# Two transformer layers: attention, gated FFN, gated linear attention, routed experts

A Trainium2 kernel in Tile, and a series of changes to it. Each change is traced through the code, then its result is given.

`xs` keeps all 32 token tiles in SBUF, and `attention`, `ffn0`, `gla` and `moe` add their results to it in turn. In `attention`, 16 sets are processed: the generator `maxima` runs ahead and finds each query's largest score, `place` and `turn` put the negated maxima into `mT`, and the main loop adds `mT` to the scores on PE and exponentiates them on ACT into `pr`. `weighted` accumulates the products of `pr` and the augmented values in `oacc` over eight chunks, and `finish` evacuates `oacc` and queues normalization, projection and the residual. Side work waits in the deques `after` and `ahead` and is issued mostly by `others()`, at most one PSUM-bank user per call. `manual_schedule` keeps PE in code order, while Tile derives the semaphores and the slot waits.

## The inputs

The reference program's inputs, by name, type and shape:

~~~text
L0_attn_x: float32 [4, 1024, 128]
L0_attn_wq: float32 [128, 128]
L0_attn_bq: float32 [128]
L0_attn_wk: float32 [128, 128]
L0_attn_bk: float32 [128]
L0_attn_wv: float32 [128, 128]
L0_attn_bv: float32 [128]
L0_attn_wo: float32 [128, 128]
L0_attn_bo: float32 [128]
L0_attn_gamma: float32 [128]
L0_attn_beta: float32 [128]
L0_ffn_w1_w: float32 [512, 128]
L0_ffn_w1_s: float32 [512]
L0_ffn_w2_w: float32 [512, 128]
L0_ffn_w2_s: float32 [512]
L0_ffn_h1_w: float32 [512, 512]
L0_ffn_h1_s: float32 [512]
L0_ffn_h2_w: float32 [512, 512]
L0_ffn_h2_s: float32 [512]
L0_ffn_w3_w: float32 [128, 512]
L0_ffn_w3_s: float32 [128]
L1_attn_Wq: float32 [128, 128]
L1_attn_Wk: float32 [128, 128]
L1_attn_Wv: float32 [128, 128]
L1_attn_Wg: float32 [128, 128]
L1_attn_Wgk1: float32 [128, 16]
L1_attn_Wgk2: float32 [16, 128]
L1_attn_bgk2: float32 [128]
L1_attn_g_norm_w: float32 [16]
L1_attn_Wo: float32 [128, 128]
L1_ffn_W1: float32 [128, 32]
L1_ffn_b1: float32 [32]
L1_ffn_W2: float32 [32, 8]
L1_ffn_b2: float32 [8]
L1_ffn_Wa: float32 [8, 128, 512]
L1_ffn_Wb: float32 [8, 512, 128]
~~~

## The kernel

This version passes the check below.

~~~python
import math
from collections import deque
from contextlib import ExitStack
import concourse.bass as bass
import concourse.tile as tile
from concourse import mybir
from concourse.masks import make_identity
F32 = mybir.dt.float32
F32R = mybir.dt.float32r
I32 = mybir.dt.int32
AF = mybir.ActivationFunctionType
ALU = mybir.AluOpType
AX = mybir.AxisListType
PSUM = bass.MemoryType.PSUM
P = 128
B, S, E = 4, 1024, 128
NT = B * S // P
TPB = S // P
EPS = 1e-5
class Block:
    def __init__(self, ctx: ExitStack, tc: tile.TileContext, ins, out):
        self.tc, self.nc, self.ins, self.out = tc, tc.nc, ins, out
        nc = self.nc
        self.const = ctx.enter_context(tc.tile_pool(name="const", bufs=1))
        self.xs = self.ctile([P, NT, E], "xs")
        self.ident = self.ctile([P, P], "ident")
        make_identity(nc, self.ident)
        self.mhalf = self.ctile([P, 16], "mhalf")
        nc.gpsimd.memset(self.mhalf, -0.5)
    def ctile(self, shape, name, dtype=F32):
        return self.const.tile(shape, dtype, name=name, tag=name)
    def load_x(self, x):
        src = x.rearrange("b s e -> (b s) e").rearrange("(n p) e -> p n e", p=P)
        h = TPB // 2
        for n in range(0, NT, h):
            self.nc.sync.dma_start(self.xs[:, n : n + h, :], src[:, n : n + h, :])
    def row_bcast(self, src, name):
        t = self.ctile([P, src.shape[0]], name)
        self.nc.sync.dma_start(t, src.partition_broadcast(P))
        return t
    def load(self, src, name):
        t = self.ctile(list(src.shape), name)
        self.nc.sync.dma_start(t, src)
        return t
    def load_later_weights(self):
        nc, ins = self.nc, self.ins
        self.ffn0_w, self.ffn0_s = {}, {}
        for name in ("w1", "w2", "h1", "h2", "w3"):
            w = ins[f"L0_ffn_{name}_w"]
            self.ffn0_w[name] = t = self.ctile([P, w.shape[0] // P, w.shape[1]], f"{name}_nat")
            nc.sync.dma_start(t, w.rearrange("(c p) i -> p c i", p=P))
            with nc.allow_non_contiguous_dma(reason="at most 512 words"):
                self.ffn0_s[name] = self.load(
                    ins[f"L0_ffn_{name}_s"].rearrange("(c p) -> p c", p=P), f"{name}_s"
                )
        self.gla_w = {
            name: self.load(ins[f"L1_attn_{name}"], f"g{name}")
            for name in ("Wq", "Wk", "Wv", "Wg", "Wgk1", "Wgk2")
        }
        heads = 8
        wo = ins["L1_attn_Wo"].rearrange("(h j) e -> j h e", h=heads)
        self.gla_w["Wo"] = t = self.ctile([P, E], "gWo")
        for j in range(wo.shape[0]):
            nc.sync.dma_start(t[j * heads : (j + 1) * heads, :], wo[j])
        self.gla_w["bgk2"] = self.load(ins["L1_attn_bgk2"].unsqueeze(1), "gbgk2")
        self.gla_w["g_norm_w"] = self.row_bcast(ins["L1_attn_g_norm_w"], "gg_norm_w")
        self.moe_w = {
            "W1": self.load(ins["L1_ffn_W1"], "mW1"),
            "b1": self.load(ins["L1_ffn_b1"].unsqueeze(1), "mb1"),
            "W2": self.load(ins["L1_ffn_W2"], "mW2"),
            "b2": self.row_bcast(ins["L1_ffn_b2"], "mb2"),
        }
    def norm_stats(self, pool, src, n):
        nc = self.nc
        st = pool.tile([P, n, 6], F32, name="ln_st", tag=f"ln_st{n}")
        mv = pool.tile([P, n, 2], F32, name="ln_mv", tag=f"ln_mv{n}")
        rs = pool.tile([P, n], F32, name="ln_rs", tag=f"ln_rs{n}")
        for i in range(n):
            nc.vector.bn_stats(st[:, i, :], src[:, i, :])
        for i in range(n):
            nc.vector.bn_aggr(mv[:, i, :], st[:, i, :])
        nc.vector.tensor_scalar(rs, mv[:, :, 1], EPS, None, ALU.add)
        nc.gpsimd.tensor_tensor(rs, rs, self.mhalf[:, :n], ALU.pow)
        return mv, rs
    def norm_apply(self, dst, src, mv, rs, i):
        self.nc.vector.tensor_scalar(
            dst, src, mv[:, i, 0:1], rs[:, i : i + 1], ALU.subtract, ALU.mult
        )
    def attention(self):
        tc, nc, ins, xs, ident = self.tc, self.nc, self.ins, self.xs, self.ident
        NC, D, T = 16, 8, 64
        NSET = 2
        NT2 = 4
        KH = 512
        scale = 1.0 / math.sqrt(D)
        with ExitStack() as ctx:
            cp = ctx.enter_context(tc.tile_pool(name="a_const", bufs=1))
            batchp = ctx.enter_context(tc.tile_pool(name="a_batch", bufs=2))
            work = ctx.enter_context(tc.tile_pool(name="a_work", bufs=2))
            expp = ctx.enter_context(tc.tile_pool(name="a_exp", bufs=5))
            ps_big = ctx.enter_context(tc.tile_pool(name="a_psb", bufs=3, space=PSUM))
            ps_acc = ctx.enter_context(tc.tile_pool(name="a_psa", bufs=1, space=PSUM))
            ps_misc = ctx.enter_context(tc.tile_pool(name="a_psm", bufs=1, space=PSUM))
            def ct(shape, name, dtype=F32):
                return cp.tile(shape, dtype, name=name, tag=name)
            wpad = {}
            for key in ("wq", "wk"):
                nat = ct([P, NC, D], f"{key}_nat")
                nc.sync.dma_start(nat, ins[f"L0_attn_{key}"].rearrange("i (c d) -> i c d", d=D))
                wp = ct([P, NC, 4, D], f"{key}_pad")
                nc.vector.tensor_copy(wp, nat.unsqueeze(2).to_broadcast([P, NC, 4, D]))
                wpad[key] = wp.rearrange("p c r d -> p c (r d)")
            b4 = {"wq": ct([P, NC], "bq4"), "wk": ct([P, NC], "bk4")}
            for key, bkey in (("wq", "bq"), ("wk", "bk")):
                src = ins[f"L0_attn_{bkey}"].rearrange("(c d) -> d c", d=D)
                with nc.allow_non_contiguous_dma(reason="128 words"):
                    for j in range(16):
                        nc.scalar.dma_start(b4[key][D * j : D * j + D, :], src)
            take, sign = {}, {}
            for key, m in (("wq", D), ("wk", 2 * D)):
                take[key], sign[key] = ct([P, 1], f"{key}_take"), ct([P, 1], f"{key}_sign")
                nc.vector.tensor_reduce(
                    take[key],
                    ident.rearrange("p (g h m) -> p g h m", h=2, m=m)[:, :, 1, :],
                    AX.XY,
                    ALU.add,
                )
                nc.vector.tensor_scalar(sign[key], take[key], -2.0, 1.0, ALU.mult, ALU.add)
            ones = ct([P, P], "a_ones", F32R)
            nc.vector.tensor_scalar(ones, ident, 0.0, 1.0, ALU.mult, ALU.add)
            wv = ct([P, 8, 2, D], "wv")
            nc.sync.dma_start(
                wv, ins["L0_attn_wv"].rearrange("i (h l d) -> i h l d", l=2, d=D)
            )
            wo = ct([P, E], "wo")
            nc.sync.dma_start(wo, ins["L0_attn_wo"])
            bvb = ct([P, 8, D], "bvb")
            bsrc = ins["L0_attn_bv"].rearrange("(h l d) -> l h d", l=2, d=D)
            for cl in range(2):
                nc.scalar.dma_start(
                    bvb[cl * T : (cl + 1) * T], bsrc[cl].partition_broadcast(T)
                )
            bo_b, gamma_b, beta_b = (
                self.row_bcast(ins[f"L0_attn_{k}"], f"{k}_b") for k in ("bo", "gamma", "beta")
            )
            self.load_later_weights()
            vaug = [ct([P, 8, 8, 32], f"vaug{i}") for i in range(2)]
            mxpad = [ct([P, 4, P], f"mxpad{i}") for i in range(2)]
            for t in vaug:
                nc.gpsimd.memset(t, 1.0)
            for t in mxpad:
                nc.gpsimd.memset(t, 0.0)
            def misc():
                return ps_misc.tile([P, 512], F32, name="misc", tag="misc")
            def prepare(hf):
                bt = {}
                for key in ("q", "k"):
                    bt[key] = batchp.tile([P, NSET, NC, T], F32R, name=f"{key}{hf}", tag=key)
                bt["v"] = vaug[hf % 2]
                bt["xnb"] = batchp.tile([P, NT2, E], F32, name=f"xnb{hf}", tag="xnb")
                xn = batchp.tile([P, NT2, E], F32, name=f"xn{hf}", tag="xn", bufs=1)
                xnT = batchp.tile([P, NT2 * P], F32, name=f"xnT{hf}", tag="xnT", bufs=1)
                x_h = xs[:, hf * NT2 : (hf + 1) * NT2, :]
                got = {}
                def stats():
                    got["ln"] = self.norm_stats(work, x_h, NT2)
                def apply():
                    for n in range(NT2):
                        self.norm_apply(xn[:, n, :], x_h[:, n, :], *got["ln"], n)
                    nc.gpsimd.tensor_tensor(
                        bt["xnb"], xn, bo_b.unsqueeze(1).to_broadcast([P, NT2, E]), ALU.add
                    )
                def turn():
                    ps = misc()
                    for n in range(NT2):
                        nc.tensor.transpose(ps[:, n * P : (n + 1) * P], xn[:, n, :], ident)
                    nc.scalar.copy(xnT, ps)
                def project(key, c0):
                    ps = misc()
                    ps3 = ps.rearrange("p (c n) -> p c n", c=4)
                    xj = xnT.rearrange("p (i j t) -> p j i t", j=4, t=T)
                    for cc in range(4):
                        for j in range(4):
                            nc.tensor.matmul(
                                ps3[32 * j : 32 * j + 32, cc, :],
                                wpad[key][:, c0 + cc, :],
                                xj[:, j],
                                start=True,
                                stop=True,
                            )
                    raw = work.tile([P, 4, NSET, T], F32, name="raw", tag="raw")
                    nc.vector.tensor_tensor(
                        raw,
                        ps3.rearrange("p c (i t) -> p c i t", t=T),
                        b4[key][:, c0 : c0 + 4].unsqueeze(2).unsqueeze(3)
                        .to_broadcast([P, 4, NSET, T]),
                        ALU.add,
                    )
                    hi = work.tile([P, 4, NSET, T], F32R, name="hi", tag="hi")
                    nc.vector.tensor_scalar(hi, raw, sign[key], None, ALU.mult)
                    nc.gpsimd.tensor_scalar(raw, raw, take[key], None, ALU.mult)
                    nc.gpsimd.tensor_tensor(
                        bt[key[1]][:, :, c0 : c0 + 4, :].rearrange("p i c t -> p c i t"),
                        hi.bitcast(F32),
                        raw,
                        ALU.add,
                    )
                def values():
                    ps = misc()
                    ps3 = ps.rearrange("p (g n) -> p g n", g=8)
                    for g in range(8):
                        for cl in range(2):
                            nc.tensor.matmul(
                                ps3[cl * T : (cl + 1) * T, g, :],
                                xnT[:, g * T : (g + 1) * T],
                                wv[:, :, cl, :],
                                start=True,
                                stop=True,
                            )
                    nc.vector.tensor_tensor(
                        bt["v"][:, :, :, 0:D],
                        ps3.rearrange("p g (c d) -> p g c d", d=D),
                        bvb.unsqueeze(1).to_broadcast([P, 8, 8, D]),
                        ALU.add,
                    )
                todo = [(0, stats), (0, apply), (1, turn)]
                for k in ("wq", "wk"):
                    todo += [(1, lambda k=k, c=c: project(k, c)) for c in range(0, NC, 4)]
                todo += [(1, values)]
                return bt, todo
            def maxima(s, bt, i):
                mTs[s] = mT = work.tile([P, NC * T], F32R, name="mT", tag="mT")
                qf = bt["q"][:, i].rearrange("p c t -> p (c t)")
                kf = bt["k"][:, i].rearrange("p c t -> p (c t)")
                nm = work.tile([P, 2, 8, 4], F32, name="nm", tag="nm")
                def step(n, jp):
                    ch, kh = n // 2, n % 2
                    ps = ps_big.tile([P, 2, KH], F32, name="mx", tag="big")
                    for jj in range(2):
                        j = 2 * jp + jj
                        nc.tensor.matmul(
                            ps[:, jj, :],
                            qf[32 * j : 32 * j + 32, ch * P : (ch + 1) * P],
                            kf[32 * j : 32 * j + 32, kh * KH : (kh + 1) * KH],
                            start=True,
                            stop=True,
                        )
                    nc.vector.tensor_reduce(
                        nm[:, kh, ch, 2 * jp : 2 * jp + 2], ps, AX.X, ALU.max, negate=True
                    )
                def place(h):
                    mp = mxpad[h]
                    def turn():
                        ps = misc()
                        for c in range(4):
                            nc.tensor.transpose(ps[:, c * P : (c + 1) * P], mp[:, c, :], ident)
                        nc.scalar.copy(mT[:, h * KH : (h + 1) * KH], ps)
                    sl = slice(4 * h, 4 * h + 4)
                    least = work.tile([P, 4, 4], F32, name="least", tag="least")
                    nc.vector.tensor_tensor(least, nm[:, 0, sl, :], nm[:, 1, sl, :], ALU.min)
                    hi = work.tile([P, 4, 4], F32R, name="mhi", tag="mhi")
                    nc.vector.tensor_copy(hi, least)
                    mp4 = mp.rearrange("p c (j r) -> p c j r", r=32)
                    nc.gpsimd.tensor_copy(mp4[:, :, :, 0], hi.bitcast(F32))
                    nc.gpsimd.tensor_tensor(
                        mp4[:, :, :, 1], least, hi.bitcast(F32), ALU.subtract
                    )
                    after.append((1, turn))
                for n in range(16):
                    for jp in (1, 0):
                        step(n, jp)
                        if n % 8 == 7 and jp == 0:
                            after.append((0, lambda h=n // 8: place(h)))
                        yield
            def finish(hf, i, qh, oacc, ctok, xnb):
                got = {}
                def evacuate():
                    got["o"] = work.tile([P, KH], F32, name="o", tag="o", bufs=1)
                    nc.scalar.copy(got["o"], oacc)
                def normalize():
                    ps = misc()
                    for c in range(4):
                        nc.tensor.transpose(
                            ps[:, c * P : (c + 1) * P], got["o"][:, c * P : (c + 1) * P], ident
                        )
                    ps4 = ps.rearrange("p (c j r) -> p c j r", c=4, r=32)
                    rc = work.tile([P, 4, 4], F32, name="rc", tag="rc")
                    nc.vector.reciprocal(rc, ps4[:, :, :, D])
                    cv = ctok.rearrange("p h (q c l d) -> p q l c h d", q=2, l=2, d=D)
                    for cl in range(2):
                        rows = slice(cl * T, (cl + 1) * T)
                        for jl in range(2):
                            nc.vector.tensor_tensor(
                                cv[jl * T : (jl + 1) * T, qh, cl],
                                ps4[rows, :, jl::2, 0:D],
                                rc[rows, :, jl::2].unsqueeze(3).to_broadcast([T, 4, 2, D]),
                                ALU.mult,
                            )
                def project():
                    ps = misc()
                    for h in range(2):
                        nc.tensor.transpose(ps[:, h * P : (h + 1) * P], ctok[:, h, :], ident)
                    ctxT = work.tile([P, 2 * P], F32, name="ctxT", tag="ctxT")
                    nc.scalar.copy(ctxT, ps[:, : 2 * P])
                    got["cT"] = ctxT
                def output():
                    ps = misc()
                    for h in range(2):
                        nc.tensor.matmul(
                            ps[:, h * E : (h + 1) * E],
                            got["cT"][:, h * P : (h + 1) * P],
                            wo,
                            start=True,
                            stop=True,
                        )
                    y = work.tile([P, 2, E], F32, name="y", tag="y")
                    nc.vector.tensor_tensor(
                        y,
                        ps[:, : 2 * E].rearrange("p (h e) -> p h e", h=2),
                        xnb[:, 2 * i : 2 * i + 2, :],
                        ALU.add,
                    )
                    got["y"] = y
                    got["ln"] = self.norm_stats(work, y, 2)
                def residual():
                    y = got["y"]
                    z = work.tile([P, 2, E], F32, name="z", tag="z")
                    for h in range(2):
                        self.norm_apply(z[:, h, :], y[:, h, :], *got["ln"], h)
                    n0 = hf * NT2 + 2 * i
                    xt = xs[:, n0 : n0 + 2, :]
                    def row(t):
                        return t.unsqueeze(1).to_broadcast([P, 2, E])
                    nc.gpsimd.tensor_tensor(z, z, row(gamma_b), ALU.mult)
                    nc.gpsimd.tensor_tensor(z, z, row(beta_b), ALU.add)
                    nc.gpsimd.tensor_tensor(xt, xt, z, ALU.add)
                evacuate()
                after.append((1, normalize))
                if qh:
                    after.extend([(1, project), (1, output), (0, residual)])
            def weighted(pend):
                for j in range(4):
                    nc.tensor.matmul(
                        pend["oacc"][32 * j : 32 * j + 32, :],
                        pend["v"][:, j, pend["ch"], :],
                        pend["p"][j // 2][:, j % 2, :],
                        start=pend["ch"] == 0,
                        stop=pend["ch"] == 7,
                    )
                if pend["ch"] == 7:
                    pend["finish"]()
            n_half = NT // NT2
            sets = [(hf, i) for hf in range(n_half) for i in range(NSET)]
            after = deque()
            ahead = deque()
            mTs = {}
            halves = {}
            LEAD = 10
            def all_maxima():
                for s, (hf, i) in enumerate(sets):
                    while i == 0 and ahead:
                        ahead.popleft()[1]()
                    yield from maxima(s, halves[hf], i)
            halves[0], todo = prepare(0)
            for _, f in todo:
                f()
            follow = all_maxima()
            manual = tc.manual_schedule(engines={mybir.EngineType.PE})
            manual.__enter__()
            for _ in range(LEAD):
                for jp in range(2):
                    next(follow)
                while after:
                    after.popleft()[1]()
            def others():
                for queue in (after, ahead):
                    if queue:
                        banks, f = queue.popleft()
                        f()
                        if banks:
                            return
            pend = None
            for s, (hf, i) in enumerate(sets):
                cur = halves[hf]
                if i == 0 and hf + 1 < n_half:
                    halves[hf + 1], todo = prepare(hf + 1)
                    ahead.extend(todo)
                qf = cur["q"][:, i].rearrange("p c t -> p (c t)")
                kf = cur["k"][:, i].rearrange("p c t -> p (c t)")
                ctok = work.tile([P, 2, E], F32, name="ctok", tag="ctok")
                for qh in range(2):
                    oacc = ps_acc.tile([P, KH], F32, name="oacc", tag="oacc")
                    for ch in range(8):
                        mT = mTs[s]
                        pt = []
                        for jp in range(2):
                            if jp and pend:
                                weighted(pend)
                            ps = ps_big.tile([P, 2, KH], F32, name="sc", tag="big")
                            for jj in range(2):
                                rows = slice(32 * (2 * jp + jj), 32 * (2 * jp + jj) + 32)
                                nc.tensor.matmul(
                                    ps[:, jj, :],
                                    kf[rows, ch * P : (ch + 1) * P],
                                    qf[rows, qh * KH : (qh + 1) * KH],
                                    start=True,
                                    stop=False,
                                )
                            for jj in range(2):
                                rows = slice(32 * (2 * jp + jj), 32 * (2 * jp + jj) + 32)
                                nc.tensor.matmul(
                                    ps[:, jj, :],
                                    ones[rows, :],
                                    mT[rows, qh * KH : (qh + 1) * KH],
                                    start=False,
                                    stop=True,
                                )
                            pr = expp.tile([P, 2, KH], F32, name="pr", tag="pr")
                            nc.scalar.activation(pr, ps, AF.Exp, scale=scale)
                            pt.append(pr)
                            if not jp:
                                others()
                            next(follow, None)
                        pend = dict(
                            oacc=oacc, v=cur["v"][:, 4 * i : 4 * i + 4], ch=ch, p=pt,
                            finish=(lambda a=(hf, i, qh, oacc, ctok, cur["xnb"]): finish(*a))
                            if ch == 7 else None,
                        )
            manual.__exit__(None, None, None)
            weighted(pend)
            while after:
                after.popleft()[1]()
    def turned_norm(self, pool, ps_pool, src, tag, n, keep=None):
        nc = self.nc
        mv, rs = self.norm_stats(pool, src, n)
        xn = keep
        if xn is None:
            xn = pool.tile([P, n, E], F32, name=f"{tag}n", tag=f"{tag}n")
        out = pool.tile([P, n * P], F32, name=f"{tag}T", tag=f"{tag}T")
        for h in range(0, n, 4):
            ps = ps_pool.tile([P, 512], F32, name=f"{tag}ps", tag="turn")
            for k in range(4):
                self.norm_apply(xn[:, h + k, :], src[:, h + k, :], mv, rs, h + k)
                nc.tensor.transpose(ps[:, k * P : (k + 1) * P], xn[:, h + k, :], self.ident)
            nc.vector.tensor_copy(out[:, h * P : (h + 4) * P], ps)
        return out
    def ffn0(self):
        tc, nc, xs, ident = self.tc, self.nc, self.xs, self.ident
        FC, TB = 4, 512
        w_nat = self.ffn0_w
        with ExitStack() as ctx:
            cp = ctx.enter_context(tc.tile_pool(name="f_const", bufs=1))
            work = ctx.enter_context(tc.tile_pool(name="f_work", bufs=2))
            ps_t = ctx.enter_context(tc.tile_pool(name="f_pst", bufs=2, space=PSUM))
            ps_m = ctx.enter_context(tc.tile_pool(name="f_psm", bufs=6, space=PSUM))
            wT = {}
            for name in ("w1", "w2", "h1", "h2", "w3"):
                nat = w_nat[name]
                oc_n, ic_n = nat.shape[1], nat.shape[2] // P
                t = cp.tile([P, ic_n, oc_n * P], F32, name=f"{name}T", tag=f"{name}T")
                for ic in range(ic_n):
                    ps = ps_t.tile([P, 512], F32, name="wps", tag="turn")
                    for oc in range(oc_n):
                        nc.tensor.transpose(
                            ps[:, oc * P : (oc + 1) * P], nat[:, oc, ic * P : (ic + 1) * P], ident
                        )
                    nc.any.tensor_copy(t[:, ic, :], ps[:, : oc_n * P])
                wT[name] = t
            sc = self.ffn0_s
            def linear(name, src, oc):
                ps = ps_m.tile([P, TB], F32, name="mm", tag="mm")
                n = wT[name].shape[1]
                for ic in range(n):
                    nc.tensor.matmul(
                        ps,
                        wT[name][:, ic, oc * P : (oc + 1) * P],
                        src[:, ic, :],
                        start=ic == 0,
                        stop=ic == n - 1,
                    )
                return ps
            def col(name, oc):
                return sc[name][:, oc : oc + 1]
            n_blocks = B * S // TB
            turned = self.turned_norm(work, ps_t, xs[:, 0:4, :], "f", 4)
            for blk in range(n_blocks):
                xT = turned.unsqueeze(1)
                h = work.tile([P, FC, TB], F32, name="h", tag="h")
                for oc in range(FC):
                    gate = linear("w1", xT, oc)
                    val = linear("w2", xT, oc)
                    sg = work.tile([P, TB], F32, name="sg", tag="sg")
                    nc.scalar.activation(sg, gate, AF.Silu, scale=col("w1", oc))
                    nc.vector.scalar_tensor_tensor(
                        h[:, oc, :], val, col("w2", oc), sg, ALU.mult, ALU.mult
                    )
                if blk + 1 < n_blocks:
                    n1 = 4 * (blk + 1)
                    turned = self.turned_norm(work, ps_t, xs[:, n1 : n1 + 4, :], "f", 4)
                for name in ("h1", "h2"):
                    g = work.tile([P, FC, TB], F32, name=f"g_{name}", tag=f"g_{name}")
                    for oc in range(FC):
                        ps = linear(name, h, oc)
                        nc.scalar.activation(g[:, oc, :], ps, AF.Gelu, scale=col(name, oc))
                    h = g
                ps = linear("w3", h, 0)
                yT = work.tile([P, TB], F32, name="yT", tag="yT")
                nc.vector.tensor_scalar(yT, ps, col("w3", 0), None, ALU.mult)
                self.add_turned(ps_t, yT, 4 * blk)
    def add_turned(self, ps_pool, yT, n0):
        nc = self.nc
        ps = ps_pool.tile([P, 512], F32, name="yps", tag="turn")
        for k in range(4):
            nc.tensor.transpose(ps[:, k * P : (k + 1) * P], yT[:, k * P : (k + 1) * P], self.ident)
        xt = self.xs[:, n0 : n0 + 4, :]
        nc.vector.tensor_tensor(xt, ps.rearrange("p (k e) -> p k e", k=4), xt, ALU.add)
    def gla(self):
        tc, nc, xs, ident = self.tc, self.nc, self.xs, self.ident
        H, HK, HV, GLR, HB = 8, 16, 16, 16, 512
        NH = S // HB
        with ExitStack() as ctx:
            cp = ctx.enter_context(tc.tile_pool(name="g_const", bufs=1))
            batchp = ctx.enter_context(tc.tile_pool(name="g_batch", bufs=2))
            work = ctx.enter_context(tc.tile_pool(name="g_work", bufs=2))
            ps_t = ctx.enter_context(tc.tile_pool(name="g_pst", bufs=2, space=PSUM))
            ps_v = ctx.enter_context(tc.tile_pool(name="g_psv", bufs=4, space=PSUM))
            ps_o = ctx.enter_context(tc.tile_pool(name="g_pso", bufs=1, space=PSUM))
            def ct(shape, name):
                return cp.tile(shape, F32, name=name, tag=name)
            nat = self.gla_w
            wgk1, wgk2, wo = nat["Wgk1"], nat["Wgk2"], nat["Wo"]
            bgk, gn_row = nat["bgk2"], nat["g_norm_w"]
            eps = ct([P, 1], "geps")
            nc.vector.memset(eps, EPS)
            wg = ct([P, HV, H], "gWg_p")
            nc.vector.tensor_copy(wg, nat["Wg"].rearrange("i (h j) -> i j h", h=H))
            wv_rep = ct([P, HV, H, HK], "gWv_rep")
            nc.vector.tensor_copy(
                wv_rep,
                nat["Wv"].rearrange("i (h j) -> i j h", h=H).unsqueeze(3)
                .to_broadcast([P, HV, H, HK]),
            )
            sel = ct([P, 4, 4, H], "gsel")
            nc.vector.memset(sel, 0.0)
            for a in range(4):
                nc.vector.tensor_reduce(
                    sel[:, a, a, :], ident.rearrange("p (h k) -> p h k", k=HK), AX.X, ALU.add
                )
            hmask = ct([P, H], "ghmask")
            nc.vector.tensor_reduce(
                hmask, ident.rearrange("p (j h) -> p h j", h=H), AX.X, ALU.add
            )
            mean = ct([P, HV, H], "gmean")
            nc.vector.tensor_scalar(
                mean, hmask.unsqueeze(1).to_broadcast([P, HV, H]), 1.0 / HV, None, ALU.mult
            )
            jm = ct([P, HV], "gjm")
            nc.vector.tensor_reduce(jm, ident.rearrange("p (j h) -> p j h", h=H), AX.X, ALU.add)
            nc.vector.tensor_tensor(jm, jm, gn_row, ALU.mult)
            gn = ct([P, 1], "ggn")
            nc.vector.tensor_reduce(gn, jm, AX.X, ALU.add)
            def bank(name):
                return ps_t.tile([P, HB], F32, name=name, tag="turn")
            def prepare(b):
                n0 = b * TPB
                xT = self.turned_norm(batchp, ps_t, xs[:, n0 : n0 + TPB, :], "g", TPB)
                qT = batchp.tile([P, S], F32, name="qT", tag="qT")
                kT = batchp.tile([P, S], F32, name="kT", tag="kT")
                dec = batchp.tile([P, S], F32, name="dec", tag="dec")
                low = work.tile([P, S], F32, name="low", tag="low", bufs=1)
                nc.scalar.preload_act_table_set("natural_log_exp_and_others")
                for hb in range(NH):
                    cols = slice(hb * HB, (hb + 1) * HB)
                    ps = bank("qps")
                    nc.tensor.matmul(ps, nat["Wq"], xT[:, cols], start=True, stop=True)
                    nc.scalar.mul(qT[:, cols], ps, HK ** -0.5)
                    ps = bank("kps")
                    nc.tensor.matmul(ps, nat["Wk"], xT[:, cols], start=True, stop=True)
                    nc.scalar.copy(kT[:, cols], ps)
                    ps = bank("lps")
                    nc.tensor.matmul(ps[:GLR], wgk1, xT[:, cols], start=True, stop=True)
                    lr = work.tile([GLR, HB], F32, name="lr", tag="lr")
                    nc.vector.tensor_copy(lr, ps[:GLR])
                    ps = bank("zps")
                    nc.tensor.matmul(ps, wgk2, lr, start=True, stop=True)
                    nc.vector.tensor_scalar(low[:, cols], ps, bgk, 0.0, ALU.add, ALU.min)
                    nc.scalar.activation(dec[:, cols], ps, AF.Abs, bias=bgk)
                nc.scalar.activation(dec, dec, AF.Exp, scale=-1.0)
                nc.scalar.activation(dec, dec, AF.Ln, bias=1.0)
                nc.gpsimd.tensor_tensor(low, low, dec, ALU.subtract)
                nc.scalar.activation(dec, low, AF.Exp, scale=1.0 / 16.0)
                return xT, qT, kT, dec
            cur = prepare(0)
            for b in range(B):
                xT, qT, kT, dec = cur
                acc = [ps_o.tile([P, HB], F32, name=f"acc{hb}", tag=f"acc{hb}") for hb in range(NH)]
                def gather(a, qhs):
                    for hb in range(NH):
                        for jq in range(4):
                            nc.tensor.matmul(
                                acc[hb][32 * jq : 32 * jq + 32, :],
                                sel[:, a].rearrange("p a h -> p (a h)"),
                                qhs[jq][:, hb * HB : (hb + 1) * HB],
                                start=a == 0,
                                stop=a == 3,
                            )
                pend = None
                for a in range(4):
                    qhs = []
                    for jq in range(4):
                        j = 4 * jq + a
                        kv = work.tile([P, S], F32, name="kv", tag="kv")
                        for hb in range(NH):
                            cols = slice(hb * HB, (hb + 1) * HB)
                            vr = ps_v.tile([P, HB], F32, name="vr", tag="vr")
                            nc.tensor.matmul(
                                vr,
                                wv_rep[:, j].rearrange("p h k -> p (h k)"),
                                xT[:, cols],
                                start=True,
                                stop=True,
                            )
                            nc.vector.tensor_tensor(kv[:, cols], vr, kT[:, cols], ALU.mult)
                        hs = work.tile([P, S], F32, name="hs", tag="hs")
                        nc.vector.tensor_tensor_scan(hs, dec, kv, 0.0, ALU.mult, ALU.add)
                        qh = work.tile([P, S], F32, name="qh", tag="qh", bufs=8)
                        nc.gpsimd.tensor_tensor(qh, hs, qT, ALU.mult)
                        qhs.append(qh)
                    if pend:
                        gather(*pend)
                    pend = (a, qhs)
                if b + 1 < B:
                    cur = prepare(b + 1)
                gather(*pend)
                gated = work.tile([P, S], F32, name="gated", tag="gated")
                rms = work.tile([P, S], F32, name="rms", tag="rms", bufs=1)
                for hb in range(NH):
                    cols = slice(hb * HB, (hb + 1) * HB)
                    nc.scalar.activation(rms[:, cols], acc[hb], AF.Square)
                    ps = bank("ms")
                    nc.tensor.matmul(
                        ps, mean.rearrange("p j h -> p (j h)"), rms[:, cols], start=True, stop=True
                    )
                    nc.scalar.activation(rms[:, cols], ps, AF.Ln, bias=eps)
                nc.scalar.activation(rms, rms, AF.Exp, scale=-0.5)
                for hb in range(NH):
                    cols = slice(hb * HB, (hb + 1) * HB)
                    nc.vector.scalar_tensor_tensor(
                        gated[:, cols], acc[hb], gn, rms[:, cols], ALU.mult, ALU.mult
                    )
                    ps = bank("gps")
                    nc.tensor.matmul(
                        ps, wg.rearrange("p j h -> p (j h)"), xT[:, cols], start=True, stop=True
                    )
                    sg = work.tile([P, HB], F32, name="sg", tag="sg")
                    nc.scalar.activation(sg, ps, AF.Silu)
                    nc.gpsimd.tensor_tensor(gated[:, cols], gated[:, cols], sg, ALU.mult)
                    ps = bank("ops")
                    for k in range(4):
                        lo = hb * HB + k * P
                        nc.tensor.matmul(
                            ps[:, k * E : (k + 1) * E],
                            gated[:, lo : lo + P],
                            wo,
                            start=True,
                            stop=True,
                        )
                    n0 = b * TPB + 4 * hb
                    xt = xs[:, n0 : n0 + 4, :]
                    nc.vector.tensor_tensor(xt, ps.rearrange("p (k e) -> p k e", k=4), xt, ALU.add)
    def moe(self):
        tc, nc, ins, xs = self.tc, self.nc, self.ins, self.xs
        Z, K, RH, FF, FC, TB = 8, 3, 32, 512, 4, 512
        with ExitStack() as ctx:
            cp = ctx.enter_context(tc.tile_pool(name="m_const", bufs=1))
            batchp = ctx.enter_context(tc.tile_pool(name="m_batch", bufs=2))
            work = ctx.enter_context(tc.tile_pool(name="m_work", bufs=2))
            ps_t = ctx.enter_context(tc.tile_pool(name="m_pst", bufs=2, space=PSUM))
            ps_h = ctx.enter_context(tc.tile_pool(name="m_psh", bufs=4, space=PSUM))
            ps_z = ctx.enter_context(tc.tile_pool(name="m_psz", bufs=2, space=PSUM))
            def ct(shape, name, dtype=F32):
                return cp.tile(shape, dtype, name=name, tag=name)
            w1, b1, w2, b2 = (self.moe_w[k] for k in ("W1", "b1", "W2", "b2"))
            before = ct([P, Z, Z], "mbefore")
            nc.vector.memset(before, 0.0)
            zone = ct([P, Z], "mzone")
            rank_no = ct([P, K, Z], "mrank_no")
            for e in range(Z):
                if e:
                    nc.vector.memset(before[:, e, :e], 1.0)
                nc.vector.memset(zone[:, e : e + 1], float(e * P))
            for k in range(K):
                nc.vector.memset(rank_no[:, k, :], float(k))
            row_i = ct([P, 1], "mrow_i", I32)
            nc.gpsimd.iota(row_i, [[0, 1]], base=0, channel_multiplier=1)
            row_f = ct([P, 1], "mrow_f")
            nc.vector.tensor_copy(row_f, row_i)
            wa_rows = ins["L1_ffn_Wa"].rearrange("e d f -> (e d) f")
            wb_rows = ins["L1_ffn_Wb"].rearrange("e (p c) d -> (e p) (c d)", c=FC)
            def route(b, xT):
                pooled = work.tile([P, 1], F32, name="pooled", tag="pooled")
                nc.vector.tensor_reduce(pooled, xT, AX.X, ALU.add)
                ps = ps_t.tile([P, 512], F32, name="r1", tag="turn")
                nc.tensor.matmul(ps[:RH, 0:1], w1, pooled, start=True, stop=True)
                hid = work.tile([RH, 1], F32, name="hid", tag="hid")
                nc.scalar.activation(hid, ps[:RH, 0:1], AF.Tanh, bias=b1, scale=1.0 / S)
                hid_all = work.tile([RH, P], F32, name="hid_all", tag="hid_all")
                nc.vector.tensor_copy(hid_all, hid.to_broadcast([RH, P]))
                ps = ps_t.tile([P, 512], F32, name="r2", tag="turn")
                nc.tensor.matmul(ps[:, :Z], hid_all, w2, start=True, stop=True)
                lg = work.tile([P, Z], F32, name="lg", tag="lg")
                nc.vector.tensor_tensor(lg, ps[:, :Z], b2, ALU.add)
                nmax = work.tile([P, 1], F32, name="nmax", tag="nmax")
                nc.vector.tensor_reduce(nmax, lg, AX.X, ALU.max, negate=True)
                pr = work.tile([P, Z], F32, name="pr", tag="pr")
                nc.scalar.activation(pr, lg, AF.Exp, bias=nmax)
                tot = work.tile([P, 1], F32, name="tot", tag="tot")
                nc.vector.tensor_reduce(tot, pr, AX.X, ALU.add)
                nc.vector.reciprocal(tot, tot)
                nc.vector.tensor_scalar(pr, pr, tot, None, ALU.mult)
                other = pr.unsqueeze(1).to_broadcast([P, Z, Z])
                own = pr.unsqueeze(2).to_broadcast([P, Z, Z])
                gt = work.tile([P, Z, Z], F32, name="gt", tag="gt")
                eq = work.tile([P, Z, Z], F32, name="eq", tag="eq")
                nc.vector.tensor_tensor(gt, other, own, ALU.is_gt)
                nc.vector.tensor_tensor(eq, other, own, ALU.is_equal)
                nc.vector.tensor_tensor(eq, eq, before, ALU.mult)
                nc.vector.tensor_tensor(gt, gt, eq, ALU.add)
                rank = work.tile([P, Z], F32, name="rank", tag="rank")
                nc.vector.tensor_reduce(rank, gt, AX.X, ALU.add)
                hot = work.tile([P, K, Z], F32, name="hot", tag="hot")
                nc.vector.tensor_tensor(
                    hot, rank.unsqueeze(1).to_broadcast([P, K, Z]), rank_no, ALU.is_equal
                )
                pick = work.tile([P, K, Z], F32, name="pick", tag="pick")
                nc.vector.tensor_tensor(
                    pick, hot, pr.unsqueeze(1).to_broadcast([P, K, Z]), ALU.mult
                )
                wt = work.tile([P, K], F32, name="wt", tag="wt")
                nc.vector.tensor_reduce(wt, pick, AX.X, ALU.add)
                nc.vector.tensor_reduce(tot, wt, AX.X, ALU.add)
                nc.vector.reciprocal(tot, tot)
                nc.vector.tensor_scalar(wt, wt, tot, None, ALU.mult)
                nc.vector.tensor_tensor(
                    hot, hot, zone.unsqueeze(1).to_broadcast([P, K, Z]), ALU.mult
                )
                at = work.tile([P, K], F32, name="at", tag="at")
                nc.vector.tensor_reduce(at, hot, AX.X, ALU.add)
                nc.vector.tensor_scalar(at, at, row_f, None, ALU.add)
                at_i = work.tile([P, K], I32, name="at_i", tag="at_i")
                nc.vector.tensor_copy(at_i, at)
                zones = []
                for k in range(K):
                    wa = batchp.tile([P, FF], F32, name=f"wa{k}", tag=f"wa{k}")
                    wb = batchp.tile([P, FC * E], F32, name=f"wb{k}", tag=f"wb{k}")
                    for t, src in ((wa, wa_rows), (wb, wb_rows)):
                        nc.gpsimd.indirect_dma_start(
                            out=t,
                            out_offset=None,
                            in_=src,
                            in_offset=bass.IndirectOffsetOnAxis(ap=at_i[:, k : k + 1], axis=0),
                        )
                    nc.vector.tensor_scalar(wb, wb, wt[:, k : k + 1], None, ALU.mult)
                    zones.append((wa.rearrange("d (p c) -> d c p", c=FC), wb))
                return zones
            def prepare(b):
                x_b = xs[:, b * TPB : (b + 1) * TPB, :]
                xn = batchp.tile([P, TPB, E], F32, name="xn", tag="xn")
                xT = self.turned_norm(batchp, ps_t, x_b, "m", TPB, keep=xn)
                zones = route(b, xT)
                nc.gpsimd.tensor_tensor(x_b, x_b, xn, ALU.add)
                return xT, zones
            dst = self.out.rearrange("b s e -> (b s) e").rearrange("(n p) e -> p n e", p=P)
            cur = prepare(0)
            for b in range(B):
                xT, zones = cur
                for hb in range(S // TB):
                    zT = ps_z.tile([P, TB], F32, name="zT", tag="zT")
                    steps = [(k, fc) for k in range(K) for fc in range(FC)]
                    pend = []
                    def down():
                        n, g = pend.pop(0)
                        k, fc = steps[n]
                        nc.tensor.matmul(
                            zT,
                            zones[k][1][:, fc * E : (fc + 1) * E],
                            g,
                            start=n == 0,
                            stop=n == len(steps) - 1,
                        )
                    for n, (k, fc) in enumerate(steps):
                        ps = ps_h.tile([P, TB], F32, name="up", tag="up")
                        nc.tensor.matmul(
                            ps,
                            zones[k][0][:, fc, :],
                            xT[:, hb * TB : (hb + 1) * TB],
                            start=True,
                            stop=True,
                        )
                        g = work.tile([P, TB], F32, name="g", tag="g", bufs=4)
                        nc.scalar.activation(g, ps, AF.Gelu_apprx_tanh)
                        pend.append((n, g))
                        if len(pend) > 2:
                            down()
                    if hb == 0 and b + 1 < B:
                        cur = prepare(b + 1)
                    while pend:
                        down()
                    zS = work.tile([P, TB], F32, name="zS", tag="zS")
                    nc.vector.tensor_copy(zS, zT)
                    n0 = b * TPB + 4 * hb
                    self.add_turned(ps_t, zS, n0)
                    nc.sync.dma_start(dst[:, n0 : n0 + 4, :], xs[:, n0 : n0 + 4, :])
def tile_block(tc, ins, out):
    with ExitStack() as ctx:
        k = Block(ctx, tc, ins, out)
        k.load_x(ins["L0_attn_x"])
        k.attention()
        k.ffn0()
        k.gla()
        k.moe()
_INS = [
    "L0_attn_x", "L0_attn_wq", "L0_attn_bq", "L0_attn_wk", "L0_attn_bk", "L0_attn_wv",
    "L0_attn_bv", "L0_attn_wo", "L0_attn_bo", "L0_attn_gamma", "L0_attn_beta",
    "L0_ffn_w1_w", "L0_ffn_w1_s", "L0_ffn_w2_w", "L0_ffn_w2_s", "L0_ffn_h1_w", "L0_ffn_h1_s",
    "L0_ffn_h2_w", "L0_ffn_h2_s", "L0_ffn_w3_w", "L0_ffn_w3_s",
    "L1_attn_Wq", "L1_attn_Wk", "L1_attn_Wv", "L1_attn_Wg", "L1_attn_Wgk1", "L1_attn_Wgk2",
    "L1_attn_bgk2", "L1_attn_g_norm_w", "L1_attn_Wo",
    "L1_ffn_W1", "L1_ffn_b1", "L1_ffn_W2", "L1_ffn_b2", "L1_ffn_Wa", "L1_ffn_Wb",
]
def kernel(**inputs):
    import numpy as np
    import concourse.bacc as bacc
    from concourse.bass_utils import run_bass_kernel_spmd
    nc = bacc.Bacc("TRN2", target_bir_lowering=False, num_devices=1)
    arrays, args = {}, {}
    for name in _INS:
        a = np.ascontiguousarray(inputs[name])
        arrays[f"in_{name}"] = a
        args[name] = nc.dram_tensor(
            f"in_{name}", a.shape, mybir.dt.from_np(a.dtype), kind="ExternalInput"
        ).ap()
    out = nc.dram_tensor("out_0", (B, S, E), F32, kind="ExternalOutput").ap()
    with tile.TileContext(nc) as tc:
        tile_block(tc, args, out)
    r = run_bass_kernel_spmd(nc, [arrays], core_ids=[0])
    return r.results[0]["out_0"]
~~~

## The check

Each version is built for the chip and then run in the instruction-level simulator with its race detector on. The run must end, and the outputs must be finite and agree with the reference within bounds. A version can fail by a data race (a PSUM bank conflict among them), a semaphore race, a deadlock, NaN or inf, wrong values, a read of memory that it has not written, or a refusal by the build. The simulator fills memory that was never written with NaN and refuses most reads of bytes that still belong to an earlier tile. Tile gives a tile its slot at its first write; tiles of one tag take their slots in the order in which the code first writes them, while other ready work may be reordered; a deadlock over slots is found when the kernel is built.

## Change 1, to the kernel above

~~~diff
--- before.py
+++ after.py
@@ -269,9 +269,9 @@
                 for n in range(16):
                     for jp in (1, 0):
                         step(n, jp)
-                        if n % 8 == 7 and jp == 0:
-                            after.append((0, lambda h=n // 8: place(h)))
                         yield
+                    if n % 8 == 7:
+                        after.append((0, lambda h=n // 8: place(h)))
             def finish(hf, i, qh, oacc, ctok, xnb):
                 got = {}
                 def evacuate():
@@ -394,8 +394,6 @@
                         mT = mTs[s]
                         pt = []
                         for jp in range(2):
-                            if jp and pend:
-                                weighted(pend)
                             ps = ps_big.tile([P, 2, KH], F32, name="sc", tag="big")
                             for jj in range(2):
                                 rows = slice(32 * (2 * jp + jj), 32 * (2 * jp + jj) + 32)
@@ -418,9 +416,11 @@
                             pr = expp.tile([P, 2, KH], F32, name="pr", tag="pr")
                             nc.scalar.activation(pr, ps, AF.Exp, scale=scale)
                             pt.append(pr)
+                            if jp and pend:
+                                weighted(pend)
+                            next(follow, None)
                             if not jp:
                                 others()
-                            next(follow, None)
                         pend = dict(
                             oacc=oacc, v=cur["v"][:, 4 * i : 4 * i + 4], ch=ch, p=pt,
                             finish=(lambda a=(hf, i, qh, oacc, ctok, cur["xnb"]): finish(*a))
~~~

The change queues `place` when the `maxima` generator resumes after its `yield`, moves `weighted(pend)` behind the second `pr` of a chunk, and calls `others()` after `next(follow, None)`. Two things are to be checked: whether each half of `mT` is written by `turn` before the score matmuls that read it, and whether the five `pr` slots of `expp` cover all tiles live until `weighted` reads them.

`maxima` yields 32 times per set, and the lead makes 20 calls of `next(follow)`. Number the passes of a set k = 0 to 31, with `jp` 0 at even k and `qh` 1 from k = 16; pass k of set s makes call 32s + 21 + k. `place(1)` of set s is queued on call 32s + 33, k = 12, and `place(0)` of set s + 1 on call 32s + 49, k = 28. Both passes then reach `others()`, which runs `place`; `turn` follows at k = 14 or 30. Entries of `finish`, queued at k = 1 and 17, are gone by k = 8 and 18. The reads start at k = 16 and at k = 0 of set s + 1. Set 0's first half is drained inside the lead. Each half is written first.

`weighted(pend)` reads the two `pr` of the previous chunk after the current two: four live tiles, five slots. Chunk c owns tiles 2c and 2c + 1, and its `weighted` stands on PE behind the scores of tile 2c + 3. The slot of tile 2c is next wanted by tile 2c + 5, whose scores come later, so no circle forms.

Verdict: it passes the check.

Result: the version passed the check.

## Change 2, on top of change 1

~~~diff
--- before.py
+++ after.py
@@ -416,10 +416,11 @@
                             pr = expp.tile([P, 2, KH], F32, name="pr", tag="pr")
                             nc.scalar.activation(pr, ps, AF.Exp, scale=scale)
                             pt.append(pr)
-                            if jp and pend:
-                                weighted(pend)
                             next(follow, None)
-                            if not jp:
+                            if jp:
+                                if pend:
+                                    weighted(pend)
+                            else:
                                 others()
                         pend = dict(
                             oacc=oacc, v=cur["v"][:, 4 * i : 4 * i + 4], ch=ch, p=pt,
~~~

The change moves `weighted(pend)` behind `next(follow, None)` in the second pass over `jp`, with `others()` remaining in the first. Two things are to be checked: whether the PE order of `sc`, `mx` and `weighted` lets the `big` and `pr` slots be released without a circular wait, and whether the work `finish` and `place` put in `after` is issued before its results are read.

PE now has, per chunk, `sc`, `mx`, the work of `others()`, `sc`, `mx`, `weighted`. In steady state, with three `big` slots, an `sc` takes the slot of the `mx` two passes back, freed by its `tensor_reduce`, and an `mx` takes the slot of the previous pass's `sc`, freed by its exponential. Chunk c owns `pr` tiles 2c and 2c + 1. Its `weighted` stands behind the `mx` of pass 2c + 3, which waits for exponential 2c + 2. That one needs the slot of tile 2c − 3, read by `weighted` of chunk c − 2 in pass 2c − 1, earlier on PE. Nothing in front of a `weighted` waits for it.

Number a set's passes k = 0 to 31. `place` is queued by `next` at k = 12 and 28 and run by `others()` there; `turn` follows at 14 and 30, before the reads at 16 and at 0 of the next set. `finish` runs at k = 17 and 1, before the next `oacc` is written at 19 and 3. `normalize` comes at 18 and 2, then `project`, `output` and `residual` at 4, 6 and 8, each after its source.

Verdict: it passes the check.

Result: the version passed the check.

## Change 3, on top of change 1

~~~diff
--- before.py
+++ after.py
@@ -416,11 +416,9 @@
                             pr = expp.tile([P, 2, KH], F32, name="pr", tag="pr")
                             nc.scalar.activation(pr, ps, AF.Exp, scale=scale)
                             pt.append(pr)
-                            if jp and pend:
-                                weighted(pend)
-                            next(follow, None)
                             if not jp:
                                 others()
+                            next(follow, None)
                         pend = dict(
                             oacc=oacc, v=cur["v"][:, 4 * i : 4 * i + 4], ch=ch, p=pt,
                             finish=(lambda a=(hf, i, qh, oacc, ctok, cur["xnb"]): finish(*a))
~~~

The change removes `weighted(pend)` from the chunk loop, leaving the call after `manual.__exit__`, and places `next(follow, None)` behind `others()`. Two things are to be checked: whether `turn` has written each half of `mT` before the score matmuls read it, and whether every chunk's `pr` tiles are accumulated into `oacc` and every `finish` is run.

`maxima` queues `place(1)` only when it resumes after its 32nd `yield`, which is call 33 of `next`. The lead makes 20 calls, and pass k of set 0 (k = 0 to 31, `qh` 1 from k = 16) makes call 21 + k, so call 33 falls at k = 12. That pass has already run `others()`. `place(1)` runs in `others()` at k = 14 and appends `turn`, which `others()` reaches at k = 16, behind that pass's scores. Those matmuls read `mT[rows, qh * KH : (qh + 1) * KH]` with `qh` 1, columns 512 to 1023. The lead wrote only columns 0 to 511, so the tile has its slot but this half was never written.

Of 256 chunks, only the last reaches `weighted`, with `start` false because its `ch` is 7, and `finish` runs for one `oacc` of 32. This second fault ruins the attention result, but its only call comes after the whole loop, whereas set 0 reads the unwritten half in its 17th pass.

Verdict: it reads memory that it has not written, or goes out of bounds.

Result: the version read memory that it had not written, or went out of bounds.

~~~text
RuntimeError: Attempt to read data for sbuf tensor mT_462 (id: 77) accessed memory that's uninitialized
~~~
